# Causal intra-chunk attention split into two 64-key halves: mask, score matmuls, score evacuation, value matmuls and interleave weights

A Trainium2 kernel in Tile, reviewed for correctness before it was run.

## The reference

~~~python
import numpy as np
import jax
import jax.numpy as jnp
def _softmax(x, axis=-1):
    return jax.nn.softmax(x, axis=axis)
def _gelu(x):
    return jax.nn.gelu(x, approximate=True)
def _silu(x):
    return jax.nn.silu(x)
def _sigmoid(x):
    return jax.nn.sigmoid(x)
def _layernorm(x, axis=-1, eps=1e-05):
    m = jnp.mean(x, axis=axis, keepdims=True)
    v = jnp.var(x, axis=axis, keepdims=True)
    return (x - m) / jnp.sqrt(v + eps)
def _scatter_add(tgt, idx, src, axis=0):
    return tgt.at[idx].add(src)
def _segment_sum(src, seg, n):
    return jax.ops.segment_sum(src, seg, n)
kernel_name = 'mk_hybrid_d1_jaxref_r4_f501b4'
def setup_inputs(seed: int=0):
    np.random.seed(seed)
    _w = jnp.asarray
    def _L0_attn_a_setup():
        import jax, jax.numpy as jnp
        import numpy as np
        D_MODEL = 256
        D_STATE = 16
        DT_RANK = 64
        DT_MIN = 0.001
        DT_MAX = 0.1
        key = jax.random.key(seed)
        ks = jax.random.split(key, 7)
        B, S = (2, 512)
        return {'x': jax.random.normal(ks[0], (B, S, D_MODEL), jnp.float32), 'w_in': jax.random.normal(ks[1], (D_MODEL, D_MODEL), jnp.float32) / np.sqrt(D_MODEL).astype(np.float32), 'w_x': jax.random.normal(ks[2], (D_MODEL, DT_RANK + 2 * D_STATE), jnp.float32) / np.sqrt(D_MODEL).astype(np.float32), 'w_dt': jax.random.normal(ks[3], (DT_RANK, D_MODEL), jnp.float32) / np.sqrt(DT_RANK).astype(np.float32), 'b_dt': jnp.zeros((D_MODEL,), jnp.float32), 'A_log': jax.random.normal(ks[5], (D_MODEL, D_STATE), jnp.float32) * 0.5, 'Dp': jax.random.normal(ks[6], (D_MODEL,), jnp.float32)}
    _L0_attn_a_in = _L0_attn_a_setup()
    def _L0_attn_b_setup():
        import jax, jax.numpy as jnp
        import numpy as np
        from jax import lax
        N_EMBD = 256
        N_HEAD = 16
        HEAD_DIM = N_EMBD // N_HEAD
        EPS = 1e-06
        B, T = (4, 512)
        def _feature_map(x):
            return jax.nn.elu(x) + 1.0
        key = jax.random.key(seed)
        ks = jax.random.split(key, 5)
        scale = 1.0 / np.sqrt(N_EMBD)
        return {'x': jax.random.normal(ks[0], (B, T, N_EMBD), jnp.float32), 'W_attn': jax.random.normal(ks[1], (N_EMBD, 3 * N_EMBD), jnp.float32) * scale, 'b_attn': jax.random.normal(ks[2], (3 * N_EMBD,), jnp.float32) * 0.01, 'W_proj': jax.random.normal(ks[3], (N_EMBD, N_EMBD), jnp.float32) * scale, 'b_proj': jax.random.normal(ks[4], (N_EMBD,), jnp.float32) * 0.01}
    _L0_attn_b_in = _L0_attn_b_setup()
    def _L0_ffn_setup():
        import jax, jax.numpy as jnp
        import numpy as np
        BLOCK = 16
        _GRID = jnp.array([0.0, 0.5, 1.0, 1.5, 2.0, 3.0, 4.0, 6.0], dtype=jnp.float32)
        _MID = jnp.array([0.25, 0.75, 1.25, 1.75, 2.5, 3.5, 5.0], dtype=jnp.float32)
        def fp4_quant_dequant(x):
            shape = x.shape
            xb = x.reshape(shape[:-1] + (shape[-1] // BLOCK, BLOCK))
            scale = jnp.max(jnp.abs(xb), axis=-1, keepdims=True) / 6.0
            scale = jnp.maximum(scale, jnp.float32(1e-12))
            xn = xb / scale
            idx = jnp.searchsorted(_MID, jnp.abs(xn))
            q = _GRID[idx] * jnp.sign(xn) * scale
            return q.reshape(shape)
        def fp4_linear(x, w):
            xq = fp4_quant_dequant(x)
            wq = fp4_quant_dequant(w)
            return jnp.einsum('bsk,nk->bsn', xq, wq)
        key = jax.random.key(seed)
        k1, k2, k3, k4 = jax.random.split(key, 4)
        H, I = (256, 704)
        x = jax.random.normal(k1, (4, 1024, H), dtype=jnp.float32)
        w_gate = jax.random.normal(k2, (I, H), dtype=jnp.float32) * 0.02
        w_up = jax.random.normal(k3, (I, H), dtype=jnp.float32) * 0.02
        w_down = jax.random.normal(k4, (H, I), dtype=jnp.float32) * 0.02
        return {'x': x, 'w_gate': w_gate, 'w_up': w_up, 'w_down': w_down}
    _L0_ffn_in = _L0_ffn_setup()
    _d = {'L0_attn_a_x': _L0_attn_a_in['x'], 'L0_attn_a_w_in': _L0_attn_a_in['w_in'], 'L0_attn_a_w_x': _L0_attn_a_in['w_x'], 'L0_attn_a_w_dt': _L0_attn_a_in['w_dt'], 'L0_attn_a_b_dt': _L0_attn_a_in['b_dt'], 'L0_attn_a_A_log': _L0_attn_a_in['A_log'], 'L0_attn_a_Dp': _L0_attn_a_in['Dp'], 'L0_attn_b_W_attn': _L0_attn_b_in['W_attn'], 'L0_attn_b_b_attn': _L0_attn_b_in['b_attn'], 'L0_attn_b_W_proj': _L0_attn_b_in['W_proj'], 'L0_attn_b_b_proj': _L0_attn_b_in['b_proj'], 'L0_ffn_w_gate': _L0_ffn_in['w_gate'], 'L0_ffn_w_up': _L0_ffn_in['w_up'], 'L0_ffn_w_down': _L0_ffn_in['w_down']}
    _x0 = _d['L0_attn_a_x']
    _d['L0_attn_a_x'] = jax.random.normal(jax.random.fold_in(jax.random.key(seed), 1), (16, 512, 256), dtype=_x0.dtype)
    del _x0
    return _d
def reference(L0_attn_a_x, L0_attn_a_w_in, L0_attn_a_w_x, L0_attn_a_w_dt, L0_attn_a_b_dt, L0_attn_a_A_log, L0_attn_a_Dp, L0_attn_b_W_attn, L0_attn_b_b_attn, L0_attn_b_W_proj, L0_attn_b_b_proj, L0_ffn_w_gate, L0_ffn_w_up, L0_ffn_w_down):
    def _L0_attn_a_ref(x, w_in, w_x, w_dt, b_dt, A_log, Dp):
        import jax, jax.numpy as jnp
        import numpy as np
        D_MODEL = 256
        D_STATE = 16
        DT_RANK = 64
        DT_MIN = 0.001
        DT_MAX = 0.1
        x_in = jnp.einsum('bsd,de->bse', x, w_in)
        proj = jnp.einsum('bsd,dp->bsp', x_in, w_x)
        dt_low, Bm, Cm = jnp.split(proj, [DT_RANK, DT_RANK + D_STATE], axis=-1)
        dt = jax.nn.softplus(jnp.einsum('bsr,rd->bsd', dt_low, w_dt) + b_dt) * (DT_MAX - DT_MIN) + DT_MIN
        A = -jnp.exp(A_log)
        b, s, d = x.shape
        h0 = jnp.zeros((b, d, D_STATE), x.dtype)
        dt_tm = jnp.swapaxes(dt, 0, 1)
        u_tm = jnp.swapaxes(x_in, 0, 1)
        B_tm = jnp.swapaxes(Bm, 0, 1)
        C_tm = jnp.swapaxes(Cm, 0, 1)
        def step(h, inp):
            dtt, ut, bt, ct = inp
            dA = dtt[:, :, None] * A
            barA = jnp.exp(dA)
            inp_term = jnp.einsum('bdn,bn,bd->bn', dA, bt, ut)
            h = barA * h + inp_term[:, None, :]
            y = jnp.einsum('bdn,bn->bd', h, ct) + Dp * ut
            return (h, y)
        _, ys = jax.lax.scan(step, h0, (dt_tm, u_tm, B_tm, C_tm))
        return jnp.swapaxes(ys, 0, 1)
    def _L0_attn_b_ref(x, W_attn, b_attn, W_proj, b_proj):
        import jax, jax.numpy as jnp
        import numpy as np
        from jax import lax
        N_EMBD = 256
        N_HEAD = 16
        HEAD_DIM = N_EMBD // N_HEAD
        EPS = 1e-06
        B, T = (4, 512)
        def _feature_map(x):
            return jax.nn.elu(x) + 1.0
        Bb, Tt, C = x.shape
        qkv = x @ W_attn + b_attn
        q, k, v = jnp.split(qkv, 3, axis=-1)
        def to_heads(t):
            return t.reshape(Bb, Tt, N_HEAD, HEAD_DIM).transpose(1, 0, 2, 3)
        q = _feature_map(to_heads(q))
        k = _feature_map(to_heads(k))
        v = to_heads(v)
        def step(carry, inp):
            kv, ksum = carry
            qt, kt, vt = inp
            kv = kv + kt[..., :, None] * vt[..., None, :]
            ksum = ksum + kt
            num = jnp.einsum('bhi,bhij->bhj', qt, kv)
            den = jnp.einsum('bhi,bhi->bh', qt, ksum)[..., None] + EPS
            return ((kv, ksum), num / den)
        init = (jnp.zeros((Bb, N_HEAD, HEAD_DIM, HEAD_DIM), x.dtype), jnp.zeros((Bb, N_HEAD, HEAD_DIM), x.dtype))
        _, y = lax.scan(step, init, (q, k, v))
        y = y.transpose(1, 0, 2, 3).reshape(Bb, Tt, C)
        return y @ W_proj + b_proj
    def _L0_ffn_ref(x, w_gate, w_up, w_down):
        import jax, jax.numpy as jnp
        import numpy as np
        BLOCK = 16
        _GRID = jnp.array([0.0, 0.5, 1.0, 1.5, 2.0, 3.0, 4.0, 6.0], dtype=jnp.float32)
        _MID = jnp.array([0.25, 0.75, 1.25, 1.75, 2.5, 3.5, 5.0], dtype=jnp.float32)
        def fp4_quant_dequant(x):
            shape = x.shape
            xb = x.reshape(shape[:-1] + (shape[-1] // BLOCK, BLOCK))
            scale = jnp.max(jnp.abs(xb), axis=-1, keepdims=True) / 6.0
            scale = jnp.maximum(scale, jnp.float32(1e-12))
            xn = xb / scale
            idx = jnp.searchsorted(_MID, jnp.abs(xn))
            q = _GRID[idx] * jnp.sign(xn) * scale
            return q.reshape(shape)
        def fp4_linear(x, w):
            xq = fp4_quant_dequant(x)
            wq = fp4_quant_dequant(w)
            return jnp.einsum('bsk,nk->bsn', xq, wq)
        gate = fp4_linear(x, w_gate)
        y = fp4_linear(x, w_up)
        h = jax.nn.silu(gate) * y
        return fp4_linear(h, w_down)
    x = L0_attn_a_x
    x = x + _L0_attn_a_ref(_layernorm(x, axis=-1), L0_attn_a_w_in, L0_attn_a_w_x, L0_attn_a_w_dt, L0_attn_a_b_dt, L0_attn_a_A_log, L0_attn_a_Dp)
    x = x + _L0_ffn_ref(_layernorm(x, axis=-1), L0_ffn_w_gate, L0_ffn_w_up, L0_ffn_w_down)
    x = x + _L0_attn_b_ref(_layernorm(x, axis=-1), L0_attn_b_W_attn, L0_attn_b_b_attn, L0_attn_b_W_proj, L0_attn_b_b_proj)
    x = x + _L0_ffn_ref(_layernorm(x, axis=-1), L0_ffn_w_gate, L0_ffn_w_up, L0_ffn_w_down)
    return x
_drawn_inputs = setup_inputs
def setup_inputs(seed=0):
    import zlib
    import numpy as np
    out = dict(_drawn_inputs(seed))
    spreads = {'L0_attn_a_b_dt': (0.0, 0.1)}
    factors = {'L0_attn_b_W_attn': 8.0,
     'L0_attn_b_b_attn': 8.0,
     'L0_attn_b_W_proj': 8.0,
     'L0_attn_b_b_proj': 8.0,
     'L0_ffn_w_gate': 8.0,
     'L0_ffn_w_up': 8.0,
     'L0_ffn_w_down': 8.0}
    for name, (base, spread) in spreads.items():
        noise = np.random.default_rng([zlib.crc32(name.encode()), seed]).standard_normal(out[name].shape)
        drawn = base * np.exp(spread * noise) if base else spread * noise
        out[name] = jnp.asarray(drawn.astype(out[name].dtype))
    for name, factor in factors.items():
        out[name] = (out[name] * factor).astype(out[name].dtype)
    return out
~~~

## The kernel before

This version passed the check below.

~~~python
import math
from contextlib import ExitStack
import concourse.bass as bass
import concourse.tile as tile
from concourse import mybir
from concourse.bass import ts
from concourse.masks import make_identity
from concourse._compat import with_exitstack
F32 = mybir.dt.float32
BF16 = mybir.dt.bfloat16
AF = mybir.ActivationFunctionType
ALU = mybir.AluOpType
AX = mybir.AxisListType
PSUM = bass.MemoryType.PSUM
P = 128
BLK = 16
STEP = 4194304.0
FLOOR = 8389632.0
TWELFTH = 0.08333334
@with_exitstack
def kernel_body(
    ctx: ExitStack,
    tc: tile.TileContext,
    x: bass.AP,
    w_in: bass.AP,
    w_x: bass.AP,
    w_dt: bass.AP,
    b_dt: bass.AP,
    a_log: bass.AP,
    d_skip: bass.AP,
    w_attn: bass.AP,
    b_attn: bass.AP,
    w_proj: bass.AP,
    b_proj: bass.AP,
    w_gate: bass.AP,
    w_up: bass.AP,
    w_down: bass.AP,
    out: bass.AP,
):
    nc = tc.nc
    B, S, D = x.shape
    NS = a_log.shape[1]
    R = w_dt.shape[0]
    FF = w_gate.shape[0]
    NH = 16
    HD = D // NH
    NC = S // P
    ND = D // P
    NR = (FF + P - 1) // P
    HF = FF // 2
    HB = P // HD
    G8 = P // NS
    NBAR = 2
    NSP = 3
    NV = 2
    NSM = 6
    DT_MIN, DT_MAX = 0.001, 0.1
    LN_EPS, DEN_EPS = 1e-5, 1e-6
    const = ctx.enter_context(tc.tile_pool(name="const", bufs=1))
    ps = ctx.enter_context(tc.tile_pool(name="ps", bufs=7, space=PSUM))
    ps_y = ctx.enter_context(tc.tile_pool(name="ps_y", bufs=1, space=PSUM))
    dram = ctx.enter_context(
        tc.tile_pool(name="dram", bufs=2, space=bass.MemoryType.DRAM)
    )
    state = {"bar": 0, "v": 0}
    def bank(name):
        return ps.tile([P, 512], F32, tag="bank", name=name)
    xp = ctx.enter_context(tc.tile_pool(name="xp", bufs=4))
    small = ctx.enter_context(tc.tile_pool(name="small", bufs=2))
    one = ctx.enter_context(tc.tile_pool(name="one", bufs=1))
    acts = [ctx.enter_context(tc.tile_pool(name="act0", bufs=1))]
    def load(b):
        xt = xp.tile([P, NC, D], F32, tag="x", name=f"x_{b}")
        nc.sync.dma_start(xt, x[b].rearrange("(c p) d -> p c d", p=P))
        return xt
    xs = [load(0)]
    begun, turned, stats = {}, {}, {}
    w_in_sb = const.tile([P, ND, D], F32, name="w_in_sb")
    nc.sync.dma_start(w_in_sb, w_in.rearrange("(k p) e -> p k e", p=P))
    ident = const.tile([P, P], F32, name="ident")
    make_identity(nc, ident)
    ones = const.tile([P, P], F32, name="ones")
    nc.gpsimd.memset(ones, 1.0)
    neg_half = const.tile([P, NC], F32, name="neg_half")
    nc.gpsimd.memset(neg_half, -0.5)
    LN_C = math.exp(-DT_MIN / (DT_MAX - DT_MIN))
    half_c = const.tile([P, 1], F32, name="half_c")
    nc.gpsimd.memset(half_c, 0.5 * LN_C)
    causal = const.tile([P, P], F32, name="causal")
    nc.gpsimd.affine_select(
        out=causal, in_=ones, compare_op=ALU.is_ge, fill=0.0, base=0,
        pattern=[[1, P]], channel_multiplier=-1,
    )
    squares = const.tile([P, D], BF16, name="squares")
    odd_heads = const.tile([P, 1], F32, name="odd_heads")
    nc.vector.tensor_reduce(
        odd_heads, ident.rearrange("p (a b i) -> p a b i", b=2, i=HD)[:, :, 1, :],
        AX.XY, ALU.add,
    )
    blocks = const.tile([P, HB, HD], F32, name="blocks")
    nc.gpsimd.memset(blocks, 1.0)
    nc.gpsimd.affine_select(
        out=blocks, in_=blocks, compare_op=ALU.is_ge, fill=0.0, base=0,
        pattern=[[-HD, HB], [0, HD]], channel_multiplier=1,
    )
    nc.gpsimd.affine_select(
        out=blocks, in_=blocks, compare_op=ALU.is_ge, fill=0.0, base=HD - 1,
        pattern=[[HD, HB], [0, HD]], channel_multiplier=-1,
    )
    fold8 = const.tile([P, G8], F32, name="fold8")
    nc.vector.tensor_reduce(
        fold8, ident.rearrange("p (q c) -> p c q", c=G8), AX.X, ALU.add
    )
    red = const.tile([P, 4, 32], F32, name="red")
    nc.gpsimd.memset(red, 0.0)
    for j in range(4):
        nc.vector.tensor_copy(red[:, j, j * G8 : (j + 1) * G8], fold8)
    b_dt_sb = const.tile([P, ND], F32, name="b_dt_sb")
    d_sb = const.tile([P, ND], F32, name="d_sb")
    b_qk_sb = const.tile([P, 2 * ND], F32, name="b_qk_sb")
    with nc.allow_non_contiguous_dma(reason="a few small vectors, once"):
        nc.scalar.dma_start(b_dt_sb, b_dt.rearrange("(k p) -> p k", p=P))
        nc.scalar.dma_start(d_sb, d_skip.rearrange("(k p) -> p k", p=P))
        nc.scalar.dma_start(b_qk_sb, b_attn[0 : 2 * D].rearrange("(k p) -> p k", p=P))
    vpads = [const.tile([P, NH // 2, 4, HD], F32, name=f"vpad{i}") for i in range(NV)]
    for t in vpads:
        nc.gpsimd.memset(t, 0.0)
    bars = [const.tile([P, 2, S], F32, name=f"bar{i}") for i in range(NBAR)]
    a_sb = const.tile([P, ND, NS], F32, name="a_sb")
    nc.sync.dma_start(a_sb, a_log.rearrange("(k p) n -> p k n", p=P))
    base = bars[0][:, 0, 0 : ND * NS].rearrange("p (k n) -> p k n", n=NS)
    nc.gpsimd.memset(base, math.e)
    nc.gpsimd.tensor_tensor(a_sb, base, a_sb, ALU.pow)
    nc.vector.tensor_scalar(a_sb, a_sb, -1.0, None, ALU.mult)
    a_rep = const.tile([P, ND, NS, G8], F32, name="a_rep")
    for k in range(ND):
        nc.gpsimd.tensor_copy(
            a_rep[:, k], a_sb[:, k].unsqueeze(2).to_broadcast([P, NS, G8])
        )
    NG = D // G8
    a_col = const.tile([P, NG], F32, name="a_col")
    a_rows = one.tile([P, ND, S], F32, tag="u", name="a_rows")
    nc.sync.dma_start(a_rows[:NG, 0, :P], a_log.rearrange("(g i) n -> g (i n)", i=G8))
    nc.vector.tensor_copy(
        a_rows[:NG, 1, :P].rearrange("g (n i) -> g n i", i=G8),
        a_rows[:NG, 0, :P].rearrange("g (i n) -> g n i", i=G8),
    )
    pt = bank("pt_a")
    nc.tensor.transpose(pt[:, :NG], a_rows[:NG, 1, :P], ident[:NG, :NG])
    nc.scalar.copy(a_col, pt[:, :NG])
    nc.gpsimd.tensor_tensor(a_col, base.rearrange("p k n -> p (k n)"), a_col, ALU.pow)
    nc.vector.tensor_scalar(a_col, a_col, -0.5, None, ALU.mult)
    d_diag = const.tile([P, ND, P], F32, name="d_diag")
    b_relu = const.tile([P, ND], F32, name="b_relu")
    for e in range(ND):
        nc.vector.tensor_scalar(d_diag[:, e], ident, d_sb[:, e : e + 1], None, ALU.mult)
    nc.vector.tensor_scalar(b_relu, b_dt_sb, DT_MAX - DT_MIN, None, ALU.mult)
    for t in bars:
        nc.gpsimd.memset(t[:, :, 0:1], 0.0)
    w_qkv_sb = const.tile([P, ND, 3 * D], F32, name="w_qkv_sb")
    nc.scalar.dma_start(w_qkv_sb, w_attn.rearrange("(k p) e -> p k e", p=P))
    w_o_sb = const.tile([P, ND, D], F32, name="w_o_sb")
    nc.scalar.dma_start(w_o_sb, w_proj.rearrange("(k p) e -> p k e", p=P))
    def centre(w, width):
        for c0 in range(0, w.shape[2], width):
            cols = slice(c0, c0 + width)
            pm = bank(f"pm_centre_{c0}")
            for k in range(ND):
                nc.tensor.matmul(
                    pm[:, :width], ones, w[:, k, cols], start=(k == 0), stop=(k == ND - 1)
                )
            for k in range(ND):
                nc.vector.scalar_tensor_tensor(
                    w[:, k, cols], pm[:, :width], -1.0 / D, w[:, k, cols], ALU.mult, ALU.add
                )
    centre(w_in_sb, D)
    def fp4(*what):
        for _ in fp4_steps(*what):
            pass
    def fp4_steps(pool, src, n, name):
        nb = n // BLK
        amax = pool.tile([P, nb], F32, tag="q_amax", name=f"amax_{name}")
        nc.vector.tensor_reduce(
            amax, src.rearrange("p (b k) -> p b k", k=BLK), AX.X, ALU.max,
            apply_absolute_value=True,
        )
        half = pool.tile([P, nb], F32, tag="q_half", name=f"half_{name}")
        nc.vector.tensor_scalar(half, amax, -TWELFTH, -0.5e-12, ALU.mult, ALU.min)
        inv = pool.tile([P, nb], F32, tag="q_inv", name=f"inv_{name}")
        nc.vector.reciprocal(inv, half)
        def blk(t):
            return t.rearrange("p (b k) -> p b k", k=BLK)
        v = pool.tile([P, n], F32, tag="q_v", name=f"v_{name}")
        nc.vector.tensor_tensor(
            blk(v), blk(src), inv.unsqueeze(2).to_broadcast([P, nb, BLK]), ALU.mult
        )
        big = pool.tile([P, n], BF16, tag="q_big", name=f"big_{name}")
        nc.scalar.activation(big, v, AF.Abs, scale=STEP)
        yield
        nc.vector.scalar_tensor_tensor(v, big, FLOOR, v, ALU.max, ALU.subtract)
        nc.vector.scalar_tensor_tensor(v, big, FLOOR, v, ALU.max, ALU.subtract)
        nc.vector.tensor_tensor(
            blk(src), blk(v), half.unsqueeze(2).to_broadcast([P, nb, BLK]), ALU.mult
        )
    wgT = const.tile([P, ND, FF], F32, name="wgT")
    wuT = const.tile([P, ND, FF], F32, name="wuT")
    wdT = const.tile([P, NR, D], F32, name="wdT")
    NF = FF // P
    TAIL = FF - NF * P
    assert TAIL <= 64
    BV, BO = 64, 96
    nc.scalar.dma_start(wdT[BV : BV + 1, NF, :], b_attn[2 * D : 3 * D].unsqueeze(0))
    nc.scalar.dma_start(wdT[BO : BO + 1, NF, :], b_proj.unsqueeze(0))
    def ffn_weights(prep):
        raws = []
        for w, nm in ((w_gate, "g"), (w_up, "u")):
            raw = prep.tile([P, NR, D], F32, tag="raw", name=f"raw_{nm}")
            if TAIL:
                nc.gpsimd.memset(raw[:, NF, :], 0.0)
            nc.sync.dma_start(
                raw[:, 0:NF, :], w[0 : NF * P, :].rearrange("(r p) d -> p r d", p=P)
            )
            if TAIL:
                nc.sync.dma_start(raw[0:TAIL, NF, :], w[NF * P :, :])
            raws.append(raw)
        raw_d = prep.tile([P, ND, FF], F32, tag="raw", name="raw_d")
        nc.sync.dma_start(raw_d, w_down.rearrange("(k p) f -> p k f", p=P))
        yield
        quants = [
            fp4_steps(prep, raws[0].rearrange("p r d -> p (r d)"), NR * D, "wg"),
            fp4_steps(prep, raws[1].rearrange("p r d -> p (r d)"), NR * D, "wu"),
            fp4_steps(prep, raw_d.rearrange("p k f -> p (k f)"), ND * FF, "wd"),
        ]
        for which in (0, 1, 0, 2, 1, 2):
            next(quants[which], None)
            yield
        for raw, wT, nm in zip(raws, (wgT, wuT), "gu"):
            for k in range(ND):
                for r0 in range(0, NR, 4):
                    r1 = min(r0 + 4, NR)
                    width = min(r1 * P, FF) - r0 * P
                    pt = bank(f"pt_{nm}_{k}_{r0}")
                    for r in range(r0, r1):
                        nc.tensor.transpose(
                            pt[:, ts(r - r0, P)], raw[:, r, ts(k, P)], ident
                        )
                    nc.scalar.copy(wT[:, k, r0 * P : r0 * P + width], pt[:, :width])
                yield
        for r in range(NR):
            rows = min(P, FF - r * P)
            pt = bank(f"pt_d_{r}")
            for k in range(ND):
                nc.tensor.transpose(
                    pt[:rows, ts(k, P)], raw_d[:, k, r * P : r * P + rows], ident
                )
            nc.scalar.copy(wdT[:rows, r, :], pt[:rows, :D])
            if r % 2:
                yield
    w_z_sb = const.tile([P, ND, D], F32, name="w_z_sb")
    w_b_sb = const.tile([P, ND, P], F32, name="w_b_sb")
    w_c_sb = const.tile([P, ND, P], F32, name="w_c_sb")
    def composite_weights(prep):
        centre(w_qkv_sb, 3 * D // 2)
        w_x_sb = prep.tile([P, ND, R + 2 * NS], F32, name="w_x_sb")
        nc.sync.dma_start(w_x_sb, w_x.rearrange("(k p) e -> p k e", p=P))
        w_dt_sb = prep.tile([R, D], F32, name="w_dt_sb")
        nc.sync.dma_start(w_dt_sb, w_dt)
        w_inT = prep.tile([P, ND, D], F32, tag="w_inT", name="w_inT")
        w_loT = prep.tile([R, D], F32, tag="w_loT", name="w_loT")
        w_m = prep.tile([P, ND, D], F32, tag="w_m", name="w_m")
        for k in range(ND):
            pt = bank(f"pt_in_{k}")
            for e in range(ND):
                nc.tensor.transpose(pt[:, ts(e, P)], w_in_sb[:, e, ts(k, P)], ident)
            nc.scalar.copy(w_inT[:, k, :], pt[:, :D])
        pt = bank("pt_lo")
        for k in range(ND):
            nc.tensor.transpose(pt[:R, ts(k, P)], w_x_sb[:, k, 0:R], ident)
        nc.scalar.copy(w_loT, pt[:R, :D])
        for k in range(ND):
            pm = bank(f"pm_{k}")
            nc.tensor.matmul(pm[:, :D], w_loT[:, ts(k, P)], w_dt_sb, start=True, stop=True)
            nc.scalar.copy(w_m[:, k, :], pm[:, :D])
        w_bc = prep.tile([P, ND, 2, NS, G8], F32, tag="w_bc", name="w_bc")
        for k in range(ND):
            nc.vector.tensor_copy(
                w_bc[:, k].rearrange("p c n i -> p (c n) i"),
                w_x_sb[:, k, R:].unsqueeze(2).to_broadcast([P, 2 * NS, G8]),
            )
        for k in range(ND):
            pm = bank(f"pw_{k}")
            for e in range(ND):
                nc.tensor.matmul(
                    pm[:, :D], w_inT[:, e, ts(k, P)], w_m[:, e, :],
                    start=(e == 0), stop=(e == ND - 1),
                )
            nc.scalar.copy(w_z_sb[:, k, :], pm[:, :D])
            pm = bank(f"pbc_{k}")
            for e in range(ND):
                nc.tensor.matmul(
                    pm[:, :D], w_inT[:, e, ts(k, P)],
                    w_bc[:, e].rearrange("p c n i -> p (c n i)"),
                    start=(e == 0), stop=(e == ND - 1),
                )
            nc.scalar.copy(w_b_sb[:, k, :], pm[:, 0:P])
            nc.scalar.copy(w_c_sb[:, k, :], pm[:, P : 2 * P])
    def summed(i, name):
        sums = small.tile([P, NC], F32, tag=f"sum{i}", name=f"sum_{name}")
        dist = small.tile([P, NC], F32, tag=f"dist{i}", name=f"dist_{name}")
        return sums, dist
    def residual(xt, c, add, stats):
        sums, dist = stats
        nc.vector.scalar_tensor_tensor(
            xt[:, c, :], add, 1.0, xt[:, c, :], ALU.mult, ALU.add,
            accum_out=sums[:, c : c + 1],
        )
        nc.scalar.activation(
            squares, xt[:, c, :], AF.Square, bias=sums[:, c : c + 1], scale=-float(D),
            accum_out=dist[:, c : c + 1],
        )
    def inverse(i, var, by, name):
        shifted = small.tile([P, NC], F32, tag=f"var{i}", name=f"var_{name}")
        nc.vector.tensor_scalar(shifted, var, by, LN_EPS, ALU.mult, ALU.add)
        rstd = small.tile([P, NC], F32, tag=f"rstd{i}", name=f"rstd_{name}")
        nc.gpsimd.tensor_tensor(rstd, shifted, neg_half, ALU.pow)
        return rstd
    def layernorm(i, xt, stats, name):
        sums, dist = stats
        rstd = inverse(i, dist, 1.0 / D**3, name)
        mean = small.tile([P, NC], F32, tag=f"mean{i}", name=f"mean_{name}")
        nc.vector.tensor_scalar(mean, sums, 1.0 / D, None, ALU.mult)
        xn = acts[i].tile([P, NC, D], F32, tag="xn", name=f"xn_{name}", bufs=1)
        for c in range(NC):
            nc.vector.tensor_scalar(
                xn[:, c, :], xt[:, c, :], mean[:, c : c + 1], rstd[:, c : c + 1],
                ALU.subtract, ALU.mult,
            )
        return xn
    def to_features(pool, t, name, rstd=None):
        tT = pool.tile([P, ND, S], F32, tag="tT", name=f"tT_{name}", bufs=1)
        if rstd is not None:
            diag = small.tile([P, NC, P], F32, tag="diag", name=f"diag_{name}", bufs=1)
            for c in range(NC):
                nc.scalar.activation(diag[:, c, :], ident, AF.Copy, scale=rstd[:, c : c + 1])
        for k in range(ND):
            pt = bank(f"pt_{name}_{k}")
            for c in range(NC):
                if rstd is None:
                    nc.tensor.transpose(pt[:, ts(c, P)], t[:, c, ts(k, P)], ident)
                else:
                    nc.tensor.matmul(
                        pt[:, ts(c, P)], t[:, c, ts(k, P)], diag[:, c, :],
                        start=True, stop=True,
                    )
            nc.scalar.copy(tT[:, k, :], pt)
        return tT
    def front(b, xt):
        stats = small.tile(
            [P, NC, nc.vector.BN_STATS_DIM], F32, tag="stats", name=f"st_m{b}"
        )
        mv = small.tile([P, NC, nc.vector.BN_AGGR_DIM], F32, tag="mv", name=f"mv_m{b}")
        for c in range(NC):
            nc.vector.bn_stats(stats[:, c, :], xt[:, c, :])
            nc.vector.bn_aggr(mv[:, c, :], stats[:, c, :])
        rstd = inverse(2, mv[:, :, 1], 1.0, f"m{b}")
        yield 2.4
        turned[b] = to_features(one, xt, f"m{b}", rstd)
        yield 1
    def prologue(b):
        xnT = turned.pop(b)
        def from_xn(w, name):
            p = bank(f"{name}_{b}")
            for k in range(ND):
                nc.tensor.matmul(p, w[:, k], xnT[:, k, :], start=(k == 0), stop=(k == ND - 1))
            return p
        soft = one.tile([P, ND, S], F32, tag="soft", name=f"soft_{b}")
        dt = one.tile([P, ND, S], F32, tag="dt", name=f"dt_{b}")
        for e in range(ND):
            pz = from_xn(w_z_sb[:, :, ts(e, P)], f"pz{e}")
            nc.scalar.activation(soft[:, e, :], pz, AF.Abs, bias=b_dt_sb[:, e : e + 1])
            nc.scalar.activation(
                dt[:, e, :], pz, AF.Relu, bias=b_relu[:, e : e + 1], scale=DT_MAX - DT_MIN
            )
        yield 0.5
        u = one.tile([P, ND, S], F32, tag="u", name=f"u_{b}")
        for e in range(ND):
            nc.scalar.copy(u[:, e, :], from_xn(w_in_sb[:, :, ts(e, P)], f"pu{e}"))
        yield 0.5
        nc.scalar.activation(soft, soft, AF.Tanh, scale=0.5)
        nc.scalar.activation(soft, soft, AF.Ln, bias=half_c, scale=0.5 * LN_C)
        nc.vector.scalar_tensor_tensor(dt, soft, DT_MIN - DT_MAX, dt, ALU.mult, ALU.add)
        dd = dram.tile([ND, 2, 32, 2, S], F32, tag="dt", name=f"dd_{b}")
        for e in range(ND):
            for q in range(4):
                nc.sync.dma_start(
                    dd[e, q // 2, :, q % 2, :], dt[32 * q : 32 * q + 32, e, :]
                )
        yield 1.5
        cm = one.tile([P, S], F32, tag="cm", name=f"cm_{b}")
        nc.scalar.copy(cm, from_xn(w_c_sb, "pcm"))
        dtu = one.tile([P, ND, S], F32, tag="soft", name=f"dtu_{b}")
        nc.vector.tensor_tensor(dtu, dt, u, ALU.mult)
        pg = bank(f"pg_{b}")
        for k in range(ND):
            nc.tensor.matmul(
                pg, a_rep[:, k].rearrange("p n i -> p (n i)"), dtu[:, k, :],
                start=(k == 0), stop=(k == ND - 1),
            )
        pb = from_xn(w_b_sb, "pbm")
        inp = one.tile([P, 2, S], F32, tag="dt", name=f"inp_{b}")
        nc.scalar.copy(inp[:, 0, :], pb)
        nc.vector.tensor_tensor(inp[:, 1, :], inp[:, 0, :], pg, ALU.mult)
        nc.scalar.copy(inp[:, 0, :], inp[:, 1, :])
        begun[b] = (u, dd, inp, cm)
        yield 2.5
    def mamba(b, xt):
        u, dd, inp, cm = begun.pop(b)
        yT = one.tile([P, ND, S], F32, tag="soft", name=f"yT_{b}")
        def spread(e, j, q0):
            sp = one.tile([P, 2, S], F32, tag="sp", name=f"sp_{b}_{e}_{j}_{q0}", bufs=NSP)
            src = dd[e, q0 // 2, j * G8 : (j + 1) * G8].rearrange("i q t -> i (q t)")
            nc.sync.dma_start(
                sp.rearrange("p q t -> p (q t)"),
                src.unsqueeze(0).to_broadcast([NS, G8, 2 * S]),
            )
            return sp
        def decay(sp, e, j, q0):
            bar = bars[state["bar"] % NBAR]
            state["bar"] += 1
            for i in range(2):
                g = 16 * e + 4 * (q0 + i) + j
                nc.scalar.activation(
                    bar[:, i, 1:S], sp[:, i, 1:S], AF.Exp, scale=a_col[:, g : g + 1]
                )
            nc.scalar.activation(bar[:, :, 1:S], bar[:, :, 1:S], AF.Square)
            return bar
        steps = [(e, j, q0) for e in range(ND) for j in range(4) for q0 in (0, 2)]
        sps = [spread(*steps[at]) for at in range(NSP - 1)]
        ahead = decay(sps[0], *steps[0])
        for at, (e, j, q0) in enumerate(steps):
            bar = ahead
            if at + NSP - 1 < len(steps):
                sps.append(spread(*steps[at + NSP - 1]))
            if at + 1 < len(steps):
                ahead = decay(sps[at + 1], *steps[at + 1])
            if j == 0 and q0 == 0:
                py = ps_y.tile([P, S], F32, tag="y", name=f"py_{b}_{e}")
                nc.tensor.matmul(py, d_diag[:, e], u[:, e, :], start=True, stop=False)
            h = one.tile([P, 2, S], F32, tag="hs", name=f"h_{b}_{e}_{j}_{q0}", bufs=3)
            nc.vector.tensor_tensor_scan(
                h.rearrange("p i t -> p (i t)"), bar.rearrange("p i t -> p (i t)"),
                inp.rearrange("p i t -> p (i t)"), 0.0, ALU.mult, ALU.add,
            )
            nc.vector.tensor_tensor(h, h, cm.unsqueeze(1).to_broadcast([P, 2, S]), ALU.mult)
            if q0 == 0:
                h0 = h
            else:
                for q in range(4):
                    nc.tensor.matmul(
                        py[32 * q : 32 * q + 32, :], red[:, j, :], (h0, h)[q // 2][:, q % 2, :],
                        start=False, stop=(j == 3),
                    )
            if j == 3 and q0 == 2:
                nc.scalar.copy(yT[:, e, :], py)
            yield 3.5
        stats["f", b] = summed(0, f"f{b}")
        for c in range(0, NC, 2):
            pt = bank(f"pt_y_{b}_{c}")
            for i in range(2):
                for e in range(ND):
                    nc.tensor.transpose(
                        pt[:, ts(i * ND + e, P)], yT[:, e, ts(c + i, P)], ident
                    )
            for i in range(2):
                residual(xt, c + i, pt[:, ts(i, D)], stats["f", b])
        yield 1.7
    def ffn(i, nm, b, xt):
        act = acts[i]
        xq = layernorm(i, xt, stats.pop((nm, b)), f"{nm}{b}")
        if i == 0:
            stats["a", b] = summed(2, f"a{b}")
        key, nm = ("a", b), f"{nm}{b}"
        yield 2.2
        fp4(act, xq.rearrange("p c d -> p (c d)"), NC * D, nm)
        yield 7
        xqT = to_features(act, xq, nm)
        yield 1
        def hidden(c):
            h = act.tile([P, FF], F32, tag="h", name=f"h_{nm}_{c}", bufs=2)
            for f in range(2):
                cols = ts(f, HF)
                pg = bank(f"pg_{nm}_{c}_{f}")
                pu = bank(f"pu_{nm}_{c}_{f}")
                for pw, wT in ((pg, wgT), (pu, wuT)):
                    for k in range(ND):
                        nc.tensor.matmul(
                            pw[:, :HF], xqT[:, k, ts(c, P)], wT[:, k, cols],
                            start=(k == 0), stop=(k == ND - 1),
                        )
                hc = h[:, cols]
                nc.scalar.activation(hc, pg[:, :HF], AF.Tanh, scale=0.5)
                nc.vector.scalar_tensor_tensor(hc, hc, 1.0, pg[:, :HF], ALU.add, ALU.mult)
                nc.vector.scalar_tensor_tensor(hc, hc, 0.5, pu[:, :HF], ALU.mult, ALU.mult)
                yield 1
            fp4(act, h, FF, f"{nm}_{c}")
            hs.append(h)
            yield 5
        def down(c, h):
            hqT = act.tile([P, NR, P], F32, tag="hqT", name=f"hqT_{nm}_{c}", bufs=2)
            for r0 in range(0, NR, 4):
                r1 = min(r0 + 4, NR)
                pt = bank(f"pt_h_{nm}_{c}_{r0}")
                for r in range(r0, r1):
                    rows = min(P, FF - r * P)
                    nc.tensor.transpose(
                        pt[:rows, ts(r - r0, P)], h[:, r * P : r * P + rows], ident
                    )
                full = min(r1, NF)
                nc.scalar.copy(
                    hqT[:, r0:full, :],
                    pt[:, : (full - r0) * P].rearrange("p (r t) -> p r t", t=P),
                )
                if r1 > NF:
                    nc.scalar.copy(hqT[:TAIL, NF, :], pt[:TAIL, ts(NF - r0, P)])
            po = bank(f"po_{nm}_{c}")
            for r in range(NR):
                rows = min(P, FF - r * P)
                nc.tensor.matmul(
                    po[:, :D], hqT[:rows, r, :], wdT[:rows, r, :],
                    start=(r == 0), stop=(r == NR - 1),
                )
            if key in stats:
                residual(xt, c, po[:, :D], stats[key])
            else:
                nc.vector.tensor_tensor(xt[:, c, :], xt[:, c, :], po[:, :D], ALU.add)
        hs = []
        yield from hidden(0)
        for c in range(NC):
            if c + 1 < NC:
                yield from hidden(c + 1)
            down(c, hs[c])
            yield 0.5
    def place(h):
        return h % HB // 2, 2 * (h // HB) + h % 2
    def attention(b, xt):
        rstd = inverse(3, stats.pop(("a", b))[1], 1.0 / D**3, f"a{b}")
        stats["g", b] = summed(1, f"g{b}")
        yield 0.3
        xnT = to_features(att, xt, f"a{b}", rstd)
        yield 1
        qk = []
        for side in range(2):
            ft = att.tile([P, ND, S], F32, tag=f"qk{side}", name=f"qk_{b}_{side}", bufs=1)
            for e in range(ND):
                je = side * ND + e
                pz = bank(f"pqk_{b}_{je}")
                for k in range(ND):
                    nc.tensor.matmul(
                        pz, w_qkv_sb[:, k, ts(je, P)], xnT[:, k, :],
                        start=(k == 0), stop=(k == ND - 1),
                    )
                bias = b_qk_sb[:, je : je + 1]
                ep = att.tile([P, ND, S], F32, tag="ep", name=f"ep_{b}_{je}", bufs=1)
                nc.scalar.activation(ep[:, 0, :], pz, AF.Exp, bias=bias)
                nc.scalar.activation(ep[:, 1, :], pz, AF.Relu, bias=bias)
                nc.vector.scalar_tensor_tensor(
                    ft[:, e, :], ep[:, 0, :], 1.0, ep[:, 1, :], ALU.min, ALU.add
                )
                yield 0.7
            qk.append(ft)
        qf, kf = qk
        ko = att.tile([P, ND, S], F32, tag="ko", name=f"ko_{b}", bufs=1)
        nc.scalar.activation(ko, kf, AF.Copy, scale=odd_heads[:, 0:1])
        yield 0.1
        def scores(c):
            tok = ts(c, P)
            pv = bank(f"pv_{b}_{c}")
            for k in range(ND):
                nc.tensor.matmul(
                    pv[:, :D], xnT[:, k, tok], w_qkv_sb[:, k, 2 * D : 3 * D],
                    start=(k == 0), stop=False,
                )
            nc.tensor.matmul(
                pv[:, :D], ones[BV : BV + 1, :], wdT[BV : BV + 1, NF, :],
                start=False, stop=True,
            )
            vp = vpads[state["v"] % NV]
            state["v"] += 1
            nc.scalar.copy(
                vp[:, :, 0:4:3, :], pv[:, :D].rearrange("p (a b i) -> p a b i", b=2, i=HD)
            )
            yield 0.1
            psc = [bank(f"psc_{b}_{c}_{g}") for g in range(4)]
            for s in range(NH // 4):
                e, odd = divmod(s, 2)
                for g in range(4):
                    rows = slice(32 * g, 32 * g + (2 * HD if odd else HD))
                    nc.tensor.matmul(
                        psc[g][:, ts(s, P)], (ko if odd else kf)[rows, e, tok],
                        qf[rows, e, tok], start=True, stop=True,
                    )
            sm = []
            for g in range(4):
                t = att.tile([P, NH // 4, P], F32, tag="sm", name=f"sm_{b}_{c}_{g}", bufs=NSM)
                nc.vector.tensor_tensor(
                    t, psc[g].rearrange("p (s t) -> p s t", t=P),
                    causal.unsqueeze(1).to_broadcast([P, NH // 4, P]), ALU.mult,
                )
                sm.append(t)
            yield 2.8
            ready.append((vp, sm))
        kv = [None]
        def attend(c, vp, sm):
            tok = ts(c, P)
            pn = bank(f"pn_{b}_{c}")[:, : ND * P].rearrange("p (e t) -> p e t", t=P)
            for e in range(ND):
                if c > 0:
                    nc.tensor.matmul(
                        pn[:, e, :], kv[0][:, e, :], qf[:, e, tok], start=(e == 0), stop=False
                    )
                for odd in range(2):
                    for q in range(4):
                        h = e * HB + 2 * q + odd
                        g, slot = place(h)
                        nc.tensor.matmul(
                            pn[32 * q : 32 * q + 32, e, :],
                            vp[:, h // 2, 2 * odd : 2 * odd + 2, :], sm[g][:, slot, :],
                            start=(c == 0 and e == 0 and odd == 0),
                            stop=(e == ND - 1 and odd == 1),
                        )
            num = att.tile([P, ND, P], F32, tag="num", name=f"num_{b}_{c}")
            nc.scalar.copy(num, pn)
            dx = att.tile([P, ND * HB, HD], F32, tag="dx", name=f"dx_{b}_{c}")
            nc.gpsimd.tensor_copy(
                dx, den[:, c * NH : (c + 1) * NH].unsqueeze(2).to_broadcast([P, NH, HD])
            )
            pr = bank(f"pr_{b}_{c}")[:, : ND * P].rearrange("p (e t) -> p e t", t=P)
            for e in range(ND):
                nc.tensor.transpose(
                    pr[:, e, :], dx[:, e * HB : (e + 1) * HB, :].rearrange("p h i -> p (h i)"),
                    ident,
                )
            yT = att.tile([P, ND, P], F32, tag="yTc", name=f"yT_{b}_{c}")
            nc.vector.tensor_tensor(yT, num, pr, ALU.mult)
            if c < NC - 1:
                pk = bank(f"pk_{b}_{c}")
                for e in range(ND):
                    nc.tensor.transpose(pk[:, ts(e, P)], kf[:, e, tok], ident)
                kt = att.tile([P, D], F32, tag="kt", name=f"kt_{b}_{c}")
                nc.scalar.copy(kt, pk[:, :D])
                pkv = bank(f"pkv_{b}_{c}")[:, :D].rearrange("p (e t) -> p e t", t=P)
                if c > 0:
                    nc.tensor.matmul(pkv, ident, kv[0], start=True, stop=False)
                for e in range(ND):
                    nc.tensor.matmul(
                        pkv[:, e, :], kt[:, ts(e, P)], vp[:, 4 * e : 4 * e + 4, 0:4:3, :],
                        start=(c == 0 and e == 0), stop=(e == ND - 1),
                    )
                kv[0] = att.tile([P, ND, P], F32, tag="kv", name=f"kv_{b}_{c}")
                nc.vector.tensor_tensor(
                    kv[0], pkv,
                    blocks.rearrange("p h i -> p (h i)").unsqueeze(1).to_broadcast([P, ND, P]),
                    ALU.mult,
                )
            return yT
        def project(c, yT):
            po = bank(f"pro_{b}_{c}")
            for e in range(ND):
                nc.tensor.matmul(
                    po[:, :D], yT[:, e, :], w_o_sb[:, e, :], start=(e == 0), stop=False
                )
            nc.tensor.matmul(
                po[:, :D], ones[BO : BO + 1, :], wdT[BO : BO + 1, NF, :],
                start=False, stop=True,
            )
            residual(xt, c, po[:, :D], stats["g", b])
        ready = []
        yield from scores(0)
        run = att.tile([P, ND, S], F32, tag="ep", name=f"run_{b}", bufs=1)
        for e in range(ND):
            nc.vector.tensor_tensor_scan(
                run[:, e, :], kf[:, e, :], kf[:, e, :], 0.0, ALU.add, ALU.max
            )
        nc.vector.tensor_tensor(run, run, qf, ALU.mult)
        pden = bank(f"pden_{b}")
        for c in range(NC):
            for e in range(ND):
                nc.tensor.matmul(
                    pden[:, c * NH + e * HB : c * NH + (e + 1) * HB],
                    run[:, e, ts(c, P)], blocks[:, :, 0], start=True, stop=True,
                )
        den = small.tile([P, NC * NH], F32, tag="den", name=f"den_{b}")
        nc.vector.tensor_scalar(den, pden[:, : NC * NH], DEN_EPS, None, ALU.add)
        nc.vector.reciprocal(den, den)
        yield 4
        for c in range(NC):
            if c + 1 < NC:
                yield from scores(c + 1)
            yT = attend(c, *ready[c])
            yield 1
            project(c, yT)
            yield 0.5
    def weave(one_gen, other, skip, finish=True):
        for at, piece in enumerate(one_gen):
            yield piece
            if at >= skip:
                yield next(other, 0)
        if finish:
            yield from other
    def first(b, scanned=False):
        if b + 1 < B:
            xs.append(load(b + 1))
        more = b + 1 < B
        fr = front(b + 1, xs[b + 1]) if more else iter(())
        if not scanned:
            yield from weave(mamba(b, xs[b]), fr, 6)
        yield from fr
        yield from weave(ffn(0, "f", b, xs[b]), prologue(b + 1) if more else iter(()), 0)
    def last_ffn(b, i=1):
        yield from ffn(i, "g", b, xs[b])
        nc.sync.dma_start(out[b].rearrange("(c p) d -> p c d", p=P), xs[b])
    FIRST, CHUNKS, FRONT, ATTN, FFN2 = 76.0, 30.0, 4.15, 23.0, 40.0
    def some(gen, total):
        done = 0.0
        while done < total:
            piece = next(gen, None)
            if piece is None:
                return
            done += piece
            yield piece
    def by_turns(halves):
        done = [0.0] * len(halves)
        alive = list(range(len(halves)))
        while alive:
            i = min(alive, key=lambda i: done[i] / halves[i][1])
            try:
                done[i] += next(halves[i][0])
            except StopIteration:
                alive.remove(i)
    with tc.tile_pool(name="prep", bufs=3) as prep, tc.tile_pool(name="prep_m", bufs=1) as prep_m:
        weights = ffn_weights(prep)
        next(weights)
        composite_weights(prep_m)
        for _ in weave(front(0, xs[0]), weights, 1, False):
            pass
        for _ in weave(prologue(0), weights, 0, False):
            pass
        for _ in weave(mamba(0, xs[0]), weights, 0):
            pass
    att = ctx.enter_context(tc.tile_pool(name="att", bufs=2))
    acts.append(ctx.enter_context(tc.tile_pool(name="act1", bufs=1)))
    by_turns([(first(0, True), CHUNKS)])
    for b in range(1, B):
        new = first(b)
        at = attention(b - 1, xs[b - 1])
        halves = [(some(new, FIRST), FIRST)]
        if b > 1:
            halves.append((weave(last_ffn(b - 2), some(at, FRONT), 0), FRONT + FFN2))
        by_turns(halves)
        by_turns([(new, CHUNKS), (at, ATTN if b > 1 else FRONT + ATTN)])
    by_turns([(last_ffn(B - 2), FFN2), (attention(B - 1, xs[B - 1]), FRONT + ATTN)])
    by_turns([(last_ffn(B - 1), FFN2)])
_INS = [
    'L0_attn_a_x', 'L0_attn_a_w_in', 'L0_attn_a_w_x', 'L0_attn_a_w_dt', 'L0_attn_a_b_dt',
    'L0_attn_a_A_log', 'L0_attn_a_Dp', 'L0_attn_b_W_attn', 'L0_attn_b_b_attn',
    'L0_attn_b_W_proj', 'L0_attn_b_b_proj', 'L0_ffn_w_gate', 'L0_ffn_w_up', 'L0_ffn_w_down',
]
def kernel(**inputs):
    import numpy as _np
    import concourse.bacc as _bacc
    import concourse.tile as _tile
    from concourse import mybir as _mybir
    from concourse.bass_utils import run_bass_kernel_spmd as _run
    nc = _bacc.Bacc("TRN2", target_bir_lowering=False, num_devices=1)
    arrays, args = {}, []
    for name in _INS:
        a = _np.ascontiguousarray(inputs[name])
        arrays[f"in_{name}_dram"] = a
        args.append(nc.dram_tensor(f"in_{name}_dram", a.shape, _mybir.dt.from_np(a.dtype), kind="ExternalInput").ap())
    shape = arrays["in_L0_attn_a_x_dram"].shape
    args.append(nc.dram_tensor("out_0_dram", shape, _mybir.dt.float32, kind="ExternalOutput").ap())
    with _tile.TileContext(nc) as tc:
        kernel_body(tc, *args)
    r = _run(nc, [arrays], core_ids=[0])
    return r.results[0]["out_0_dram"]
~~~

## The change

Each 128-token chunk of the linear attention computed a full 128×128 score block per head and masked it, although a quarter of the block (late keys, early queries) is always zero. The change splits the keys into two halves of 64, so that the second half is multiplied only with the 64 queries that can see it and packed into the first 64 columns of its slot. One 64-column triangular mask then serves both halves in a single VectorE multiply, and the fully visible quarter is copied by ScalarE. The interleave weights are lowered to match the reduced VectorE work.

~~~diff
--- before.py
+++ after.py
@@ -85,13 +85,15 @@
     nc.gpsimd.memset(neg_half, -0.5)
     LN_C = math.exp(-DT_MIN / (DT_MAX - DT_MIN))
     half_c = const.tile([P, 1], F32, name="half_c")
     nc.gpsimd.memset(half_c, 0.5 * LN_C)
-    causal = const.tile([P, P], F32, name="causal")
-    nc.gpsimd.affine_select(
-        out=causal, in_=ones, compare_op=ALU.is_ge, fill=0.0, base=0,
-        pattern=[[1, P]], channel_multiplier=-1,
-    )
+    HP = P // 2
+    causal = const.tile([P, HP], F32, name="causal")
+    for s0 in (0, HP):
+        nc.gpsimd.affine_select(
+            out=causal[s0 : s0 + HP], in_=ones[s0 : s0 + HP, :HP], compare_op=ALU.is_ge,
+            fill=0.0, base=0, pattern=[[1, HP]], channel_multiplier=-1,
+        )
     squares = const.tile([P, D], BF16, name="squares")
     odd_heads = const.tile([P, 1], F32, name="odd_heads")
     nc.vector.tensor_reduce(
         odd_heads, ident.rearrange("p (a b i) -> p a b i", b=2, i=HD)[:, :, 1, :],
@@ -592,23 +594,27 @@
             yield 0.1
             psc = [bank(f"psc_{b}_{c}_{g}") for g in range(4)]
             for s in range(NH // 4):
                 e, odd = divmod(s, 2)
-                for g in range(4):
-                    rows = slice(32 * g, 32 * g + (2 * HD if odd else HD))
-                    nc.tensor.matmul(
-                        psc[g][:, ts(s, P)], (ko if odd else kf)[rows, e, tok],
-                        qf[rows, e, tok], start=True, stop=True,
-                    )
+                for s0 in (0, HP):
+                    for g in range(4):
+                        rows = slice(32 * g, 32 * g + (2 * HD if odd else HD))
+                        own = slice(c * P + s0, c * P + s0 + HP)
+                        nc.tensor.matmul(
+                            psc[g][s0 : s0 + HP, s * P : (s + 1) * P - s0], (ko if odd else kf)[rows, e, own],
+                            qf[rows, e, c * P + s0 : (c + 1) * P], start=True, stop=True,
+                        )
             sm = []
             for g in range(4):
                 t = att.tile([P, NH // 4, P], F32, tag="sm", name=f"sm_{b}_{c}_{g}", bufs=NSM)
+                pg = psc[g].rearrange("p (s t) -> p s t", t=P)
                 nc.vector.tensor_tensor(
-                    t, psc[g].rearrange("p (s t) -> p s t", t=P),
-                    causal.unsqueeze(1).to_broadcast([P, NH // 4, P]), ALU.mult,
-                )
+                    t[:, :, :HP], pg[:, :, :HP],
+                    causal.unsqueeze(1).to_broadcast([P, NH // 4, HP]), ALU.mult,
+                )
+                nc.scalar.copy(t[:HP, :, HP:], pg[:HP, :, HP:])
                 sm.append(t)
-            yield 2.8
+            yield 1.6
             ready.append((vp, sm))
         kv = [None]
         def attend(c, vp, sm):
             tok = ts(c, P)
@@ -617,18 +623,20 @@
                 if c > 0:
                     nc.tensor.matmul(
                         pn[:, e, :], kv[0][:, e, :], qf[:, e, tok], start=(e == 0), stop=False
                     )
-                for odd in range(2):
-                    for q in range(4):
-                        h = e * HB + 2 * q + odd
-                        g, slot = place(h)
-                        nc.tensor.matmul(
-                            pn[32 * q : 32 * q + 32, e, :],
-                            vp[:, h // 2, 2 * odd : 2 * odd + 2, :], sm[g][:, slot, :],
-                            start=(c == 0 and e == 0 and odd == 0),
-                            stop=(e == ND - 1 and odd == 1),
-                        )
+                for s0 in (0, HP):
+                    for odd in range(2):
+                        for q in range(4):
+                            h = e * HB + 2 * q + odd
+                            g, slot = place(h)
+                            nc.tensor.matmul(
+                                pn[32 * q : 32 * q + 32, e, s0:],
+                                vp[s0 : s0 + HP, h // 2, 2 * odd : 2 * odd + 2, :],
+                                sm[g][s0 : s0 + HP, slot, : P - s0],
+                                start=(c == 0 and e == 0 and odd == 0 and s0 == 0),
+                                stop=(e == ND - 1 and odd == 1 and s0 == HP),
+                            )
             num = att.tile([P, ND, P], F32, tag="num", name=f"num_{b}_{c}")
             nc.scalar.copy(num, pn)
             dx = att.tile([P, ND * HB, HD], F32, tag="dx", name=f"dx_{b}_{c}")
             nc.gpsimd.tensor_copy(
@@ -718,9 +726,9 @@
         yield from weave(ffn(0, "f", b, xs[b]), prologue(b + 1) if more else iter(()), 0)
     def last_ffn(b, i=1):
         yield from ffn(i, "g", b, xs[b])
         nc.sync.dma_start(out[b].rearrange("(c p) d -> p c d", p=P), xs[b])
-    FIRST, CHUNKS, FRONT, ATTN, FFN2 = 76.0, 30.0, 4.15, 23.0, 40.0
+    FIRST, CHUNKS, FRONT, ATTN, FFN2 = 76.0, 30.0, 4.15, 18.2, 40.0
     def some(gen, total):
         done = 0.0
         while done < total:
             piece = next(gen, None)
~~~

## The check

The check is the build for the chip, then a run in the instruction-level simulator with its race detector on. The run must end, and the outputs must be finite and agree with the reference within bounds. The ways it can end:

A. it passes
B. a data race: two accesses to the same memory (SBUF, PSUM or DRAM) that nothing orders, a PSUM bank conflict among them
C. a semaphore race: a wait that different increments can meet, or an increment or clear that is not ordered with a wait and can change what the wait sees
D. deadlock or hang: instructions wait on each other for ever, whether the build finds the cycle, the simulator stops, or the run times out
E. NaN or inf turns up in an output or on the way
F. wrong values: finite, but they differ from the reference by more than the check allows
G. a read of memory that was never written or still holds another tile's data, or an access out of bounds
H. the build refuses the kernel: no space, an operand or instruction that the hardware rules do not allow, or a check of the builder such as low-precision accumulation
I. the chip stops the program with an error

## The review, before the run

**Layout of the scores.** For `s0=0` the output is `psc[g][0:64, s*P:(s+1)*P]`, keys 0–63 against queries 0–127. For `s0=64` it is `psc[g][64:128, s*P:s*P+64]`, keys 64–127 against queries 64–127. The operands `own` (64 columns) and `c * P + s0 : (c + 1) * P` (128 or 64 columns) match these shapes.

**Unwritten corner.** `psc[g][64:, 64:128]` of each slot is never written, and neither is `t[64:, :, 64:]`.
- The VectorE read `pg[:, :, :HP]` covers columns 0–63 on all partitions, which both halves wrote.
- The ScalarE read `pg[:HP, :, HP:]` covers only the first half.
- `attend` reads `sm[g][s0 : s0 + HP, slot, : P - s0]`, that is `[0:64, :128]` and `[64:128, :64]`. Both are written, so no NaN reaches a matmul.

**Mask.** Both diagonal blocks need `j >= i` with a local index. The select runs twice with `base=0` on `causal[s0 : s0 + HP]`. This is right if the channel index counts from the operand's first partition. If it counted absolute partitions, rows 64–127 would be all zero and the values wrong. An operand-relative index is the natural reading, but every earlier select in the file starts at partition 0, so nothing here proves it. The top-right quarter (keys 0–63, queries 64–127) needs no mask, and the plain copy is correct.

**Accumulation in `pn`.** With `c == 0`, `start` is set only for `e=0, s0=0, odd=0`, once per 32-partition quadrant, over all 128 columns.
- `odd=1` adds. `s0=64` adds onto columns 64–127, whose bits are set.
- `e=1` finds its bits clear, overwrites at `s0=0`, then adds.
- With `c > 0` the `kv` matmul with `start=(e == 0)` covers all four quadrants first.
- A second start per quadrant would lose sums, and `s0 == 0` excludes it.
- Some columns never see `stop`, but the `e=0` columns already lacked it in the passing version.

In `psc` every matmul is its own start/stop group, so the cleared bits do no harm.

**PE tiles.** Scores use 32 rows by 64 columns at (32g, 0 or 64). Values use 64 rows by 32 columns at (0 or 64, 32q). `vp` and `sm` start on the same partition. All starts are multiples of 32 and of the tile size.

**Row tiles into one bank.** This place deserves the least trust. Rows 0–63 and rows 64–127 now write the same quadrants of `pn`, with four matmuls between two uses of one quadrant. The Trainium skill, "PSUM — Partial Sum Buffer", says different row tiles writing one bank and quadrant together can collide on silicon. The scores avoid this with one bank per row group; `pn` does not. Here both are program-ordered writes of one engine, and the check is a simulation, so an ordering by engine queue should satisfy it. A silicon run would deserve a second look.

**Two readers of one bank.** VectorE and ScalarE both read `psc[g]`, with quadrants 0–1 in common and no data dependence between them. Unordered, that would be a bank conflict. Tile serialises the accesses of two engines to one bank of a tile, so it orders them. Their writes to `t` are disjoint, and `attend` depends on both.

**Slots.** `sm` has 6 slots and each chunk uses 4. Chunk c+1's third and fourth tiles wait for `attend(c)`, as before. Meanwhile at most two `psc` banks are held, leaving 5 of 7 for `pn`, `pr`, `pk`, `pkv` and the FFN. `attend(c)` reads nothing of chunk c+1, and the `psc` writes of chunk c+1 need no `sm` slot, so there is no cycle. First-write order of `psc` and `t` is still g = 0..3.

**Interleave.** Four `scores` calls each drop 1.2, so 23.0 − 4.8 = 18.2 matches `ATTN`. `FRONT` ends before the scores and does not change. The two interleaved streams share the bank tag, the `diag` tag, the scratch tile `squares` and constants, among others.

**Numerics.** For queries 64–127 each sum becomes two 64-term fp32 partial sums. That is a rounding-level change, no larger than the existing difference from the reference.

Chances: A 0.73, B 0.11, C 0.01, D 0.03, E 0.01, F 0.05, G 0.02, H 0.03, I 0.01.

Forecast: A.

## The result

The version failed with a data race.

~~~text
PsumBankConflict: PSUM bank conflict (core 0): PE WRITE(pn_0_0_1556) and the earlier PE WRITE(pn_0_0_1556) both use PSUM bank 2, partitions 0-31, and nothing orders them: the earlier instruction is PE instruction #449 and engine PE is only synchronized with PE instructions through #438. PSUM collision: two Tensor Engine matmuls from different row tiles (stationary operands at SBUF partitions 0 and 64, tiling mode 64x32) write the same PSUM bank quadrant (partitions 0-31 and 0-31) without ordering. The PE array runs different row tiles of one tiling mode concurrently; on trn2 this is NRT error 1004 (PSUM_COLLISION) at 4 or more fp32 columns per matmul and silently wrong sums at 1-2 columns. Order the two with a semaphore wait, or put them on different banks. (neuron-cc's scheduler fences such pairs, in a pass concourse does not run; Tile serializes the accesses to each PSUM bank.)
Prior Instruction I-1561 :  PE Matmult out=[dt.float32@pn_0_0_1556_set:[[512, 32], [1, 128]]] in=[dt.float32@sm_0_0_0_1390_set+128:[[512, 64], [1, 128]], dt.float32@vpad0_117_set+32:[[512, 64], [1, 32]]] start_tensor_calc=False stop_tensor_calc=False tile_size=(64, 32) tile_position=(0, 0) 
Current Instruction I-1565 :  PE Matmult out=[dt.float32@pn_0_0_1556_set+64:[[512, 32], [1, 64]]] in=[dt.float32@sm_0_0_0_1390_set+32768:[[512, 64], [1, 64]], dt.float32@vpad0_117_set+32768:[[512, 64], [1, 32]]] start_tensor_calc=False stop_tensor_calc=False tile_size=(64, 32) tile_position=(64, 0) 
~~~

## Why

**Cause.** The value matmuls in `attend` were split by key half. The stationary operand is now `vp[s0 : s0 + HP, h // 2, 2 * odd : 2 * odd + 2, :]` and the moving one `sm[g][s0 : s0 + HP, slot, : P - s0]`. With `s0` at 0 and 64 these use two row tiles of the PE array, partitions 0–63 and 64–127. Both still write `pn[32 * q : 32 * q + 32, e, s0:]`, so both row tiles write the same quadrant of the same bank.

**The two named instructions.** The operands place them in the loop.
- I-1561 writes partitions 0–31, 128 columns from column 0, so `q=0`, `e=0`, `s0=0`. It reads `sm_0_0_0` at +128 (slot 1 of 128 columns) and `vpad0` at +32 (`2 * odd * HD`). That gives `odd=1`, `h=1`. Its tile position is (0, 0).
- I-1565 writes partitions 0–31 from column 64. It reads both operands at +32768, which is 64 partitions of 512 elements, so `s0=64`; slot 0 gives `odd=0`, `h=0`. Its tile position is (64, 0).

Both tiles carry `_0_0`, the first batch and chunk. In the loop order `s0`, `odd`, `q`, (64, 0, 0) is the fourth matmul after (0, 1, 0), with three between them, which matches 1561 and 1565.

**Why program order is not enough.** Both are PE instructions. The checker treats different row tiles of one tiling mode as concurrent and asks for a semaphore or separate banks. PE is "only synchronized with PE instructions through #438", while the prior matmul is #449. So nothing counts as ordering them.

**Why the old version was clean here.** There `vp[:, ...]` and `sm[g][:, slot, :]` span all 128 partitions, so `pn` is written from a single row tile. The score matmuls, of 16 or 32 rows, give each row group `g` its own bank `psc[g]`. The new score code keeps that.

**Repair.** None is shown. One change that keeps the split puts each key half in its own bank (not run):

~~~python
pns = [
    bank(f"pn_{b}_{c}_{i}")[:, : ND * P].rearrange("p (e t) -> p e t", t=P)
    for i in range(2)
]
# kv matmul writes pns[0]; the value matmul becomes
nc.tensor.matmul(
    pns[s0 // HP][32 * q : 32 * q + 32, e, s0:],
    vp[s0 : s0 + HP, h // 2, 2 * odd : 2 * odd + 2, :],
    sm[g][s0 : s0 + HP, slot, : P - s0],
    start=(e == 0 and odd == 0 and (c == 0 or s0 == HP)),
    stop=(e == ND - 1 and odd == 1),
)
# evacuation
nc.scalar.copy(num, pns[0])
nc.vector.tensor_tensor(num[:, :, HP:], num[:, :, HP:], pns[1][:, :, HP:], ALU.add)
~~~

Each bank then sees one row tile from the value matmuls, so the two row tiles should no longer meet in one bank. Columns 0–63 of each `e` in `pns[1]` are neither written nor read. The price is one more of the seven banks and one VectorE add per chunk. Going back to 128-partition value matmuls would also do, but `sm` must then be unpacked, with zeros in its late-key, early-query corner.

Merely reordering the loops leaves at least one unordered passage from one row tile to the other. The mask, the ScalarE copy and the `ATTN` figure play no part in the message.

**Not settled.** The message also says Tile serializes accesses to each bank. Nothing shown explains why no wait stood between these two. The run stopped at the first conflict, so later chunks, the `kv` matmul's full-array tile beside 64-row tiles, and the numbers are untested.

## On a chip

Probably it fails there too: the Trainium skill, "PSUM — Partial Sum Buffer", reports two TensorE writes from different row tiles of one tiling mode into one bank and quadrant as error 1004 at four or more fp32 columns, and these matmuls write 128 and 64. The tool message says the same. Whether this pair, four matmuls apart, actually overlaps in time on silicon is not shown.

## The review in hindsight

The review found the place and the mechanism: "Rows 0–63 and rows 64–127 now write the same quadrants of `pn`, with four matmuls between two uses of one quadrant." It even set this against the scores, which keep one bank per row group. (Three matmuls lie between, not four.) It then forecast A and gave B only 0.11.

The step that failed is "both are program-ordered writes of one engine, and the check is a simulation, so an ordering by engine queue should satisfy it." That took for granted that the race detector accepts issue order between matmuls on different row tiles, though the review allowed that silicon might not. The page it cited calls such collisions measured and leaves the synchronisation to software, because the hardware does not keep row tiles apart.

The code shows no ordering either. Between the `s0=0` and `s0=64` matmuls the code has no evacuation and no reader of `pn`, and a wait for `sm` says nothing about earlier `pn` matmuls. The description of the check also counts a PSUM bank conflict as a data race, so a hazard noted as one for silicon only should have been weighed as the likely first failure.

Its reading of the masks, the packed columns, the unwritten corner and the `start` flags is neither confirmed nor refuted by this run.

## What to carry to other kernels

When a contraction is split along partitions into pieces that accumulate in one PSUM region, write down for each piece the row tile (start partition of the stationary operand) and the bank and quadrant of the output. Two different row tiles of one tiling mode on the same bank and quadrant need a wait or an explicit drain between them, or separate banks, because issue order on TensorE does not separate them. Different column tiles of one row tile on different quadrants of one bank are not this hazard. For different row tiles compare whole banks too, since the vendor's rule quoted on the PSUM page names the bank and not the quadrant. Do not discount a hazard documented for silicon because the check is a simulation: the race detector here models this one.
